# A change to a kernel

A Trainium2 kernel in raw Bass. Each change is traced through the code before it is run; then its result is given, and at the end why.

## The inputs

From the reference program:

~~~python
kernel_name = 'mk_lm_tower_d1_tok_ids768_r4_19dda6'
~~~

The reference program's inputs, by name, type and shape:

~~~text
x: int32 [8, 256]
L0_tok_embed_table: float32 [12565, 64]
L0_tok_proj_up: float32 [192, 64]
L0_attn_Wq: float32 [192, 192]
L0_attn_bq: float32 [192]
L0_attn_Wk: float32 [192, 192]
L0_attn_bk: float32 [192]
L0_attn_Wv: float32 [192, 192]
L0_attn_bv: float32 [192]
L0_ffn_Wg: float32 [192, 4]
L0_ffn_bg: float32 [4]
L0_ffn_We: float32 [4, 192, 4]
L0_ffn_be: float32 [4, 4]
L0_ffn_W1: float32 [4, 4, 192, 768]
L0_ffn_b1: float32 [4, 4, 768]
L0_ffn_W2: float32 [4, 4, 768, 192]
L0_ffn_b2: float32 [4, 4, 192]
L0_ffn_Wp: float32 [192, 192]
L0_ffn_bp: float32 [192]
L0_ffn_gamma: float32 [192]
L0_ffn_beta: float32 [192]
~~~

## The kernel

This version passes the check below. Parts that the changes do not touch are left out, as marked.

~~~python
from contextlib import ExitStack
import numpy as np
import concourse.bass as bass
from concourse import mybir
F32 = mybir.dt.float32
F16 = mybir.dt.float16
BF16 = mybir.dt.bfloat16
I32 = mybir.dt.int32
U32 = mybir.dt.uint32
ALU = mybir.AluOpType
ACT = mybir.ActivationFunctionType
AX = mybir.AxisListType
P = 128
EPS = 1e-5
def at_least(eng, sem, count):
    if isinstance(count, int) and count <= 0:
        return
    eng.wait_ge(sem, count)
def lm_tower(nc, x, table, proj, Wq, bq, Wk, bk, Wv, bv, Wg, bg, We, be, W1, b1, W2, b2, Wp, bp, gamma, beta, out):
    B, S = x.shape
    VOCAB, RANK = table.shape
    D = proj.shape[0]
    G, E = We.shape[0], We.shape[2]
    H = W1.shape[3]
    NT = B * S // P
    TOKENS = NT * P
    CB = S // P
    DR = D - P
    D1 = D + 1
    R1 = RANK + 1
    DL = D + 4 * (1 + G)
    EX = G * E
    K = 2
    HC = H // P
    C = 1 + G
# ... lines 36 to 43 left out
    DG = D // DR
    BUSY = 9
    LATE = 3
    EARLY = (B - LATE) * CB
    FULL = K * TOKENS // P // SLOTS
    AHEAD = (FULL + 1) * SLOTS - 1
    assert (CB, RANK, K) == (2, 64, 2) and HC * P == H and S == CB * P
    ROW = 2 * D
    HB = HC // 2
    x_rows = nc.dram_tensor("x_rows", [TOKENS, ROW], F32).ap()
    y_rows = nc.dram_tensor("y_rows", [K * TOKENS + SLOTS * P, D], F32).ap()
    with ExitStack() as ctx:
        def sb(name, shape, dt=F32):
            return ctx.enter_context(nc.sbuf_tensor(name, shape, dt))
        def sem(name):
            return ctx.enter_context(nc.semaphore(name))
        diff = sb("diff", [P, P])
        ident = sb("ident", [P, P])
        before = sb("before", [P, P], BF16)
# ... lines 63 to 68 left out
        fill = sb("fill", [P, SLOTS - 1])
        carry = sb("carry", [P, EX, NT])
        row_id = sb("row_id", [P, K, NT])
        dump = sb("dump", [P, ROUNDS, SLOTS])
# ... lines 73 to 82 stand in the diff
        vkqc = sb("vkqc", [D // 2, 3, 2, R1])
        M1T = sb("M1T", [P, R1])
        M2 = sb("M2", [P, DL])
        gates = sb("gates", [D // 2, 2, C, 4])
        gates_c = sb("gates_c", [D // 2, 2, 4 * C])
        gate_b = sb("gate_b", [P, C, 4])
# ... lines 89 to 96 left out
        emb = sb("emb", [P, NT, RANK])
        lowT = sb("lowT", [P, B, P])
        h2 = sb("h2", [P, NT, D])
# ... lines 100 to 116 stand in the diff
        experts_counted, experts_mm, tokens_known = (sem(n) for n in (
            "experts_counted", "experts_mm", "tokens_known"))
        lx = sb("lx", [P, NT * C, 4])
        r4 = sb("r4", [P, NT * C])
        pmax = sb("pmax", [P, NT, C])
        lx_t, lg_t = (a[:, :, :].rearrange("p (i c) e -> p i c e", c=C) for a in (lx, lg))
        pg1 = sb("pg1", [P, NT, G])
        first = sb("first", [P, NT, C, 4])
        first_v = first[:, :, :, :].rearrange("p i c e -> p (i c) e")
        pmax_v = pmax[:, :, :].rearrange("p i c -> p (i c)")
        key = sb("key", [P, NT * C, 4])
        kmax = sb("kmax", [P, NT * C])
# ... lines 129 to 132 left out
        both = sb("both", [P, NT, EX], BF16)
# ... lines 134 to 186 left out
        pA = [ctx.enter_context(nc.psum_tensor(f"pA{u}", [P, 1024], F32)) for u in range(2)]
        pX = [ctx.enter_context(nc.psum_tensor(f"pX{u}", [P, 512], F32)) for u in range(2)]
        pY = [ctx.enter_context(nc.psum_tensor(f"pY{u}", [P, 512], F32)) for u in range(2)]
# ... lines 190 to 208 stand in the diff
        ps_rank = pX[0][:, 0:NT * EX].rearrange("p (i e) -> p i e", e=EX)
        ps_tot = pX[1][:, 0:NT * EX].rearrange("p (e i) -> p e i", e=EX)
        ps_inv = pY[0][:, 0:ST]
        ps_expert_row = pY[1][0:1, 0:P]
        ps_experts = pY[1][0:1, 0:STP]
        def ps_y(i):
            banks = [pY[0], pY[1], pA[0][:, 0:512], pA[0][:, 512:1024], pA[1][:, 0:512], pA[1][:, 512:1024]]
            return banks[i // 2 % 6][:, i % 2 * D:(i % 2 + 1) * D]
        ids_in = sem("ids_in")
        gathered = [sem(f"gathered{b}") for b in range(B)]
        proj_in, vkq_in, gate_in, tail_in, b2_in, b2p_in = (sem(n) for n in (
            "proj_in", "vkq_in", "gate_in", "tail_in", "b2_in", "b2p_in"))
        consts, idle_set, warm_set = sem("consts"), sem("idle_set"), sem("warm_set")
# ... lines 222 to 238 stand in the diff
        norm2 = sem("norm2")
        gate_b_in, gmean_mm, gates_done, gates_mm = (sem(n) for n in ("gate_b_in", "gmean_mm", "gates_done", "gates_mm"))
        lg_ready, lg_exp = sem("lg_ready"), sem("lg_exp")
# ... lines 242 to 254 left out
        ys_in = [sem(f"ys_in{b}") for b in range(B)]
# ... lines 256 to 258 left out
        W1_e = W1.rearrange("g e d h -> (g e) d h")
        b1_e = b1.rearrange("g e h -> (g e) h")
        W2_e = W2.rearrange("g e (j p) d -> (g e) p j d", p=P)
# ... lines 262 to 272 stand in the diff
        block = ctx.enter_context(nc.Block())
        @block.sync
        def _(sp):
            with nc.allow_non_contiguous_dma(reason="small weights and ids"):
                sp.dma_start(ids[:, :].rearrange("p (b c) -> p b c", c=CB),
                             x.rearrange("b (p c) -> p b c", c=CB)).then_inc(ids_in, 16)
                sp.dma_start(proj_s[:, :, 0, :], proj.rearrange("(p a) r -> p a r", a=2)).then_inc(proj_in, 16)
# ... lines 280 to 284 left out
                sp.dma_start(M2[RANK:R1, 0:D], bv.rearrange("(a d) -> a d", a=1)).then_inc(vkq_in, 16)
                we = We.rearrange("g d e -> d g e")
                sp.dma_start(gates[:, :, 0, :], Wg.rearrange("(p a) e -> p a e", a=2)).then_inc(gate_in, 16)
                for a in range(2):
                    sp.dma_start(gates[:, a, 1:C, :], we.rearrange("(p a) g e -> a p g e", a=2)[a]).then_inc(gate_in, 16)
                sp.dma_start(gate_b[:, 0, :], bg.partition_broadcast(P)).then_inc(gate_b_in, 16)
                sp.dma_start(gate_b[:, 1:C, :], be.partition_broadcast(P)).then_inc(gate_b_in, 16)
# ... lines 292 to 307 left out
            for b in range(B):
                sp.wait_ge(x2_done, b + 1)
                rows = slice(CB * b, CB * b + CB)
                for twin in range(2):
                    sp.dma_start(x_store[:, rows, :].rearrange("p i (g n f) -> p i g n f", g=DG, n=2)[:, :, :, twin, :],
                                 x2[:, rows, :].rearrange("p i (g f) -> p i g f", g=DG)).then_inc(x2_out, 16)
# ... lines 314 to 325 left out
            def renew(t, v, free):
# ... lines 327 to 329 left out
                sp.sem_inc(w1_free, 1)
                with sp.If(new != old):
                    load_w1(new, v)
                    sp.wait_ge(down_mm, free)
                    sp.sem_inc(w2_free, 1)
                    load_w2(new, v)
                with sp.Else():
                    sp.sem_inc(w1_in[v], LOAD1)
                    sp.wait_ge(down_mm, free)
                    sp.sem_inc(w2_in[v], LOAD2)
# ... lines 340 to 357 left out
            sp.sem_inc(moe_done, 1)
            for b in range(B):
                sp.dma_start(ys[:, :, CB * b:CB * b + CB, :].rearrange("p k i d -> p k (i d)"),
                             y_load[:, :, CB * b:CB * b + CB, :].rearrange("k p i d -> p k (i d)")).then_inc(ys_in[b], 16)
            for b in range(B):
                sp.wait_ge(fin_done, b + 1)
                sp.dma_start(out_b[b], fin[:, CB * b:CB * b + CB, :]).then_inc(fin_out, 16)
            sp.wait_ge(fin_out, 16 * B)
        @block.gpsimd
        def _(pool):
# ... lines 368 to 371 left out
            for i in range(NT):
                pool.indirect_dma_start(emb[:, i, :], None, table, bass.IndirectOffsetOnAxis(
# ... lines 374 to 378 left out
            pool.iota(row_id[:, 1, :], [[-1, NT]], base=-1, channel_multiplier=-NT, **iota).then_inc(consts, 1)
            pool.iota(dump[:, :, :], [[0, ROUNDS], [P, SLOTS]], base=K * TOKENS, channel_multiplier=1, **iota).then_inc(consts, 1)
            pool.memset(token_of[:, ST:STP], 0).then_inc(consts, 1)
# ... lines 382 to 388 stand in the diff
            pool.wait_ge(masks, 3)
            pool.wait_ge(runs_known, 1)
            steps = [0]
            def linked(ins):
                steps[0] += 1
                ins.then_inc(pool_done, 1)
                pool.wait_ge(pool_done, steps[0])
            linked(pool.tensor_tensor(skipped[:, :], later[:, :], run[:, :], ALU.mult))
            into = step_f[:, 0:1]
            for k in range(SLOTS - 1):
                linked(pool.tensor_tensor(tile_of[:, :], into, skipped[:, k:k + 1], ALU.add))
                into = tile_of[:, :]
            linked(pool.tensor_tensor(past[:, :], tile_of[:, :].to_broadcast([P, EX]), end_e[:, :], ALU.subtract))
            linked(pool.tensor_scalar(past[:, :], past[:, :], 0.0, None, ALU.is_ge))
            width = EX // 2
            while width:
                into = past[:, 0:width] if width > 1 else expert_f[:, :]
                linked(pool.tensor_tensor(into, past[:, 0:width], past[:, width:2 * width], ALU.add))
# ... lines 407 to 409 left out
            pool.wait_ge(x2_out, 32 * B)
            def gather(t):
                u = t % SLOTS
                at_least(pool, xs_mm, t - SLOTS + 1)
# ... lines 414 to 420 left out
            for t in range(SLOTS):
                gather(t)
                pool.sem_inc(pool_passed, 1)
            pool.wait_ge(tail_in, 48)
            pool.wait_ge(x2_done, B)
# ... lines 426 to 430 left out
            for t in range(ST):
# ... lines 432 to 442 left out
                if SLOTS <= t < SLOTS + NT:
                    pool.tensor_tensor(h2[:, t - SLOTS, :], h2[:, t - SLOTS, :], bet[:, :], ALU.add).then_inc(resid, 1)
# ... lines 445 to 448 left out
        def _(act):
            def copy(dst, src, s=None):
                ins = nc.scalar.activation(dst, src, ACT.Copy)
                if s is not None:
                    ins.then_inc(s, 1)
# ... lines 454 to 457 left out
            def exponentials(lo, hi):
                act.wait_ge(lg_ready, 1 if lo == 0 else 2)
                nc.scalar.activation(lg[:, C * lo:C * hi, :], lx[:, C * lo:C * hi, :], ACT.Exp).then_inc(lg_exp, 1)
            act.wait_ge(projT_mm, 1)
            act.wait_ge(zeros, 1)
            copy(projT[:, :].rearrange("q (p a) -> q a p", a=2), ps_pr.rearrange("q (a p) -> q a p", a=2), projT_ev)
            act.wait_ge(projT_ev, 1)
            for c in range(CB):
                rows = slice(c * RANK, (c + 1) * RANK)
                copy(PT[rows, c, 0:D], projT[rows, :], PT_done)
            act.wait_ge(idle_set, 1)
            load_table(ACT.Sqrt)
            def low_turned(b):
                act.wait_ge(low_mm, b + 1)
# ... lines 472 to 478 stand in the diff
                    for m in range(3):
                        act.wait_ge(vkqT_mm, m + 1)
                        copy(vkqT[:, m, :, :], ps_w[m], vkqT_ev)
# ... lines 482 to 488 stand in the diff
                    copy(lT[0:R1, b % 2, :], ps_lT, lT_ev)
                if stage(s, 0) and s > 0:
                    low_turned(s)
                if s == B + 1:
                    exponentials(0, EARLY)
                if stage(s, 3):
                    b = s - 3
                    act.wait_ge(att_mm, b + 1)
                    copy(h2[:, CB * b:CB * b + CB, :], ps_o[:, :, 0:D])
# ... lines 498 to 506 stand in the diff
                if s < B:
                    roots(s, s + 1)
                if s == 1:
                    act.wait_ge(M2_mm, 1)
                    copy(M2[0:RANK, 0:D].rearrange("q (p a) -> q a p", a=2), ps_m2.rearrange("q (a p) -> q a p", a=2), M2_ev)
                    act.wait_ge(kq_mm, 1)
                    copy(vkqc[:, :, :, 0:RANK], ps_vkqc, kq_ev)
                    act.wait_ge(M1_mm, 1)
                    nc.scalar.activation(M1T[0:R1, :], ps_m1, ACT.Copy, scale=float(D) ** -0.5).then_inc(M1_ev, 1)
                    act.wait_ge(gates_mm, 1)
                    copy(M2[0:R1, D:DL], ps_M2g, M2_ev)
                    for c in range(CB):
                        rows = slice(c * RANK, (c + 1) * RANK)
                        copy(PT[rows, c, D:DL], ps_PTg[rows, :], PT_done)
                if s == B:
                    load_table(ACT.Exp)
                if s == B + 1:
                    load_table(ACT.Sqrt)
            roots(B + 2, B + 1)
            load_table(ACT.Exp)
            act.wait_ge(b2T_mm, 1)
            copy(b2T_m[:, :], ps_2m)
            copy(b2T_r[:, :], ps_2r, b2T_ev)
            exponentials(EARLY, NT)
            load_table(ACT.Gelu)
            act.wait_ge(b2p_mm, 1)
            copy(b2p[:, :], ps_2p, b2p_ev)
            act.wait_ge(experts_mm, 1)
            copy(expert[:, :], ps_experts)
            copy(tiles_used[:, :], end_e[0:1, EX - 1:EX], experts_known)
            row_of = row_id[:, :, :].rearrange("p k i -> p (k i)")
            act.wait_ge(consts, 9)
            for q in range(OWN // 4):
                act.wait_ge(hot_own, q * 4 // GROUP + 1)
                for m in range(q * 4, (q + 1) * 4):
                    ins = nc.scalar.activation(hot_tile[:, m, :], hot_tile[:, m, :], ACT.Copy, scale=row_of[:, m:m + 1])
                ins.then_inc(hot_row, 1)
            def body(t, u, loads):
                v = u % 2
                act.wait_ge(up_mm, t + 1)
                at_least(act, down_mm, t - 1)
                act.wait_ge(w1_in[u], loads)
                for j in range(HC):
                    ins = nc.scalar.activation(hT[v][:, j * P:(j + 1) * P], units(v, j), ACT.Gelu, bias=b1_s[u][:, j:j + 1])
                ins.then_inc(gelu_done, 1)
# ... lines 552 to 561 left out
            load_table(ACT.Sqrt)
            def turned_mix(j):
                act.wait_ge(mixT_mm, j + 1)
                at_least(act, proj_mm, j - 1)
                copy(mixT_m[:, j % 2, :], pX[j % 2][:, 0:P])
                copy(mixT_r[:, j % 2, :], pX[j % 2][0:DR + EX + 1, P:2 * P], mixT_ev)
# ... lines 568 to 570 left out
            def root(i):
                act.wait_ge(squared, i + 1)
                nc.scalar.activation(sd3_s[:, i:i + 1], ss3[:, i:i + 1], ACT.Sqrt, bias=eps_w[:, i:i + 1],
                                     scale=0.25 / D).then_inc(sd3, 1)
            for i in range(NT + 3):
# ... lines 576 to 579 left out
                if i >= 3:
                    root(i - 3)
        @block.vector
        def _(dve):
            made = [0]
            def link(ins):
                made[0] += 1
# ... lines 587 to 593 stand in the diff
            nc.vector.memset(carry[:, :, :], 1.0)
            nc.vector.memset(unit[:, :], 1.0)
            nc.vector.memset(least[:, :], 0.0)
            nc.vector.memset(idle[:, :], 1.0).then_inc(idle_set, 1)
            nc.vector.memset(mean_w[:, :], 1.0 / D)
            link(nc.vector.memset(lh[:, :, :, RANK:R1], 1.0))
# ... lines 600 to 604 left out
            nc.vector.tensor_copy(proj_s[:, :, 1, :], proj_s[:, :, 0, :]).then_inc(proj_twice, 1)
            nc.vector.tensor_scalar(before[:, :], diff[:, :], 0.0, -1.0, ALU.is_gt, ALU.add).then_inc(masks, 1)
            dve.wait_ge(consts, 2)
            nc.vector.tensor_scalar(step_i[:, 1:2], step_i[:, 0:1], 2, None, ALU.arith_shift_right)
            link(nc.vector.tensor_scalar(step_i[:, 2:3], step_i[:, 0:1], SLOTS - 1, None, ALU.bitwise_and))
            link(nc.vector.tensor_copy(step_f[:, :], step_i[:, 1:3]))
# ... lines 611 to 644 stand in the diff
                V.tensor_tensor(lx[:, rows, :], lg[:, rows, :], r4[:, rows].unsqueeze(2).to_broadcast([P, N, 4]),
                                ALU.subtract).then_inc(lg_ready, 1)
            def top(chosen, best, prob, n, keys, kbest):
                link(V.tensor_reduce(best, prob, AX.X, ALU.max))
                link(V.tensor_tensor(chosen, prob, best.unsqueeze(2).to_broadcast([P, n, 4]), ALU.is_equal))
                link(V.tensor_tensor(keys, chosen, rank4[:, :].unsqueeze(1).to_broadcast([P, n, 4]), ALU.mult))
                link(V.tensor_reduce(kbest, keys, AX.X, ALU.max))
                return V.tensor_tensor(chosen, keys, kbest.unsqueeze(2).to_broadcast([P, n, 4]), ALU.is_equal)
            def pick(lo, hi):
                rows, tiles, n = slice(C * lo, C * hi), slice(lo, hi), hi - lo
                N = C * n
                dve.wait_ge(lg_ready, 1 if lo == 0 else 2)
                link(V.scalar_tensor_tensor(out=key[:, rows, :], in0=lx[:, rows, :], scalar=0.0,
                                            in1=rank4[:, :].unsqueeze(1).to_broadcast([P, N, 4]),
                                            op0=ALU.is_equal, op1=ALU.mult))
                link(V.tensor_reduce(kmax[:, rows], key[:, rows, :], AX.X, ALU.max))
                link(V.tensor_tensor(first_v[:, rows, :], key[:, rows, :], kmax[:, rows].unsqueeze(2).to_broadcast([P, N, 4]),
                                     ALU.is_equal))
                link(V.scalar_tensor_tensor(out=pg2[:, tiles, :], in0=first[:, tiles, 0, :], scalar=LOWEST,
                                            in1=lx_t[:, tiles, 0, :], op0=ALU.mult, op1=ALU.add))
                link(top(second[:, tiles, :], gmax2[:, tiles], pg2[:, tiles, :], n, key[:, 0:n, :], kmax[:, 0:n]))
                for k, group in enumerate((first[:, tiles, 0, :], second[:, tiles, :])):
                    ins = V.tensor_tensor(sel[:, k, tiles, :].rearrange("p i (g e) -> p i g e", g=G),
                                          group.unsqueeze(3).to_broadcast([P, n, G, E]), first[:, tiles, 1:C, :], ALU.mult)
                link(ins)
                return V.tensor_tensor(both[:, tiles, :], sel[:, 0, tiles, :], sel[:, 1, tiles, :], ALU.add)
            for s in range(STEPS):
                if stage(s, 3):
# ... lines 673 to 690 stand in the diff
                        dve.wait_ge(consts, 9)
# ... lines 692 to 723 stand in the diff
            dve.wait_ge(lg_exp, 2)
            V.tensor_reduce(r4[:, :], lg[:, :, :], AX.X, ALU.add)
            dve.wait_ge(counted, 1)
            link(V.tensor_tensor_scan(upto[:, :, :].rearrange("p e i -> p (e i)"),
                                      carry[:, :, :].rearrange("p e i -> p (e i)"),
                                      ps_tot.rearrange("p e i -> p (e i)"), 0.0, ALU.mult, ALU.add))
            link(V.scalar_tensor_tensor(out=count_i[:, 0, :], in0=upto[:, :, NT - 1], scalar=float(P - 1), in1=least[:, :],
                                        op0=ALU.add, op1=ALU.max))
            link(V.tensor_scalar(count_i[:, 1, :], count_i[:, 0, :], 7, None, ALU.arith_shift_right))
            tiles_e = count_i[:, 1, :]
            link(V.tensor_tensor_scan(end_e[:, :], unit[:, :], tiles_e, 0.0, ALU.mult, ALU.add))
            V.tensor_tensor(base_e[:, :], end_e[:, :], tiles_e, ALU.subtract).then_inc(ends_known, 1)
            dve.wait_ge(ends_known, 1)
            V.tensor_tensor(run_i[:, 0, :], end_e[:, EX - 1:EX].to_broadcast([P, SLOTS - 1]), fill[:, :], ALU.add)
            link(V.scalar_tensor_tensor(out=upto[:, :, :], in0=base_e[:, :].unsqueeze(2).to_broadcast([P, EX, NT]),
                                        scalar=float(P), in1=upto[:, :, :], op0=ALU.mult, op1=ALU.add))
            V.tensor_scalar(run_i[:, 1, :], run_i[:, 0, :], 2, None, ALU.arith_shift_right)
            link(V.tensor_tensor(place[:, :, :], ps_rank, upto[:, :, :].rearrange("p e i -> p i e"), ALU.add))
            V.tensor_scalar(steps_loaded[:, :], end_e[0:1, EX - 1:EX], float(AHEAD), None, ALU.max)
            V.tensor_copy(run[:, :], run_i[:, 1, :]).then_inc(runs_known, 1)
            link(V.tensor_tensor(placed[:, :, :, :], sel[:, :, :, :],
                                 place[:, :, :].unsqueeze(1).to_broadcast([P, K, NT, EX]), ALU.mult))
            V.tensor_tensor_scan(run_end[:, :], unit[:, 0:SLOTS - 1], run[:, :], 0.0, ALU.mult, ALU.add)
            V.tensor_scalar(run_step[:, :], run[:, :], -float(SLOTS), 1.0, ALU.mult, ALU.add)
            with nc.allow_low_precision(reason="whole numbers, one of them not zero"):
                link(V.tensor_reduce(slot_i[:, :], placed[:, :, :, :].rearrange("p k i e -> p (k i) e"), AX.X, ALU.add))
# ... lines 750 to 755 left out
            def one_hots(hots, numbers, lo, hi):
                shape = [P, hi - lo, hots.shape[2]]
                return V.tensor_tensor(hots[:, lo:hi, :], lane[:, 0:shape[2]].unsqueeze(1).to_broadcast(shape),
                                       numbers[:, lo:hi].unsqueeze(2).to_broadcast(shape), ALU.is_equal)
            def hot_lanes(lo, hi):
                one_hots(hot_lane, slot_h, lo, hi).then_inc(hot, hi - lo)
            link(V.tensor_tensor(beyond[:, :, :], slot_p[:, :].unsqueeze(1).to_broadcast(pairs),
                                 run_end[:, :].unsqueeze(2).to_broadcast(pairs), ALU.is_ge))
            V.tensor_tensor(beyond[:, :, :], beyond[:, :, :], run_step[:, :].unsqueeze(2).to_broadcast(pairs),
                            ALU.mult).then_inc(pos_step, 1)
            hot_lanes(0, GROUP)
            dve.wait_ge(pos_step, 1)
            V.tensor_reduce(moved[:, :], beyond[:, :, :].rearrange("p k m -> p m k"), AX.X, ALU.add).then_inc(pos_step, 1)
            dve.wait_ge(pos_step, 2)
            V.scalar_tensor_tensor(out=step_h[:, :], in0=slot_p[:, :], scalar=float(SLOTS), in1=moved[:, :],
                                   op0=ALU.mult, op1=ALU.add).then_inc(steps_known, 1)
            dve.wait_ge(steps_known, 1)
            one_hots(hot_tile, step_h, 0, GROUP).then_inc(hot_own, 1)
            for lo in range(GROUP, K * NT, GROUP):
                one_hots(hot_tile, step_h, lo, lo + GROUP).then_inc(hot_own, 1)
                if lo == GROUP:
                    hot_lanes(lo, lo + GROUP)
            dve.wait_ge(hot_own, K * NT // GROUP)
            V.tensor_tensor(hot_tile[:, OWN:K * NT, :], hot_tile[:, OWN:K * NT, :],
                            row_id[:, :, :].rearrange("p k i -> p (k i)")[:, OWN:K * NT].unsqueeze(2).to_broadcast(
                                [P, K * NT - OWN, ST]), ALU.mult).then_inc(hot_late, 1)
            for lo in range(2 * GROUP, K * NT, GROUP // 2):
                hot_lanes(lo, lo + GROUP // 2)
            dve.wait_ge(inv_mm, 1)
            V.tensor_scalar(inv[:, 0, :], ps_inv, 0.0, float(TOKENS), ALU.is_lt, ALU.mult)
            link(V.tensor_scalar(inv[:, 1, :], ps_inv, -1.0, None, ALU.mult))
            link(V.tensor_tensor(inv[:, 1, :], inv[:, 1, :], ps_inv, ALU.max))
            V.tensor_scalar(token_of[:, 0:ST], inv[:, 1, :], -1.0, 0.0, ALU.add, ALU.max).then_inc(tokens_known, 1)
            V.tensor_scalar(inv[:, 2, :], inv[:, 1, :], 0.5, None, ALU.is_gt)
            link(V.tensor_tensor(inv[:, 3, :], inv[:, 1, :], inv[:, 0, :], ALU.add))
            spare = dump[:, :, :].rearrange("p a b -> p (a b)")
            link(V.scalar_tensor_tensor(out=inv[:, 3, :], in0=inv[:, 3, :], scalar=-1.0, in1=spare,
                                        op0=ALU.add, op1=ALU.subtract))
            link(V.tensor_tensor(inv[:, 3, :], inv[:, 3, :], inv[:, 2, :], ALU.mult))
            V.tensor_tensor(dest_of[:, :], inv[:, 3, :], spare, ALU.add).then_inc(routed, 1)
            def turned(t, v):
                dve.wait_ge(xs_mm, t + 1)
                at_least(dve, up_mm, t - 1)
                for n in range(2):
                    ins = V.tensor_copy(xs[v][:, :, n * DR:(n + 1) * DR], pX[n][:, 0:D].rearrange("p (g t) -> p g t", g=DG))
                ins.then_inc(xs_ev, 1)
            turned(0, 0)
            link(V.reciprocal(pmax_v, r4[:, :]))
            link(V.tensor_tensor(pg1[:, :, :], second[:, :, :], lg_t[:, :, 0, :], ALU.mult))
# ... lines 805 to 818 left out
            def body(t, u, i):
# ... lines 820 to 823 left out
                V.tensor_copy(yo[u][:, :], pY[0][:, 0:D]).then_inc(y_half, 1)
                dve.wait_ge(y_half, t + 1)
                V.tensor_tensor(yo[u][:, :], pY[1][:, 0:D], yo[u][:, :], ALU.add).then_inc(y_ev, 1)
# ... lines 827 to 830 left out
            for n, w, rows in weights:
                ins = V.bn_stats(stats_w[rows, n, 0:6], w)
            link(ins)
            for n, w, rows in weights:
                ins = V.bn_aggr(stats_w[rows, n, 6:8], stats_w[rows, n, 0:6])
            link(ins)
            for n, w, rows in weights:
                ins = V.tensor_scalar(w, w, stats_w[rows, n, 6:7], None, ALU.subtract)
            ins.then_inc(centred, 1)
# ... lines 840 to 848 left out
            def mix(i):
                dve.wait_ge(ys_in[i // CB], 16)
                V.scalar_tensor_tensor(out=mixw[:, i, 0:D], in0=ys[:, 1, i, :], scalar=ratio[:, i:i + 1],
                                       in1=ys[:, 0, i, :], op0=ALU.mult, op1=ALU.add).then_inc(mix_done, 1)
            def scaled_down(i):
                dve.wait_ge(proj_mm, i + 1)
                V.scalar_tensor_tensor(out=fin[:, i, :], in0=ps_y(i), scalar=rs3[:, i:i + 1], in1=gam[:, :],
                                       op0=ALU.mult, op1=ALU.mult).then_inc(z_done, 1)
            def residual(b):
                tiles = slice(CB * b, CB * b + CB)
                dve.wait_ge(z_done, CB * b + CB)
                V.tensor_tensor(fin[:, tiles, :], fin[:, tiles, :], h2[:, tiles, :], ALU.add).then_inc(fin_done, 1)
            def step(ins, meanwhile):
                made[0] += 1
                ins.then_inc(dve_done, 1)
                count = made[0]
                meanwhile()
                dve.wait_ge(dve_done, count)
            def nothing():
                pass
            def roots_of(lo, hi, first_gap=nothing, second_gap=nothing, third_gap=nothing, last_gap=nothing):
                tiles = slice(lo, hi)
                dve.wait_ge(sd3, hi)
                V.scalar_tensor_tensor(out=ve3[:, tiles], in0=ss3[:, tiles], scalar=0.25 / D, in1=eps_w[:, tiles],
                                       op0=ALU.mult, op1=ALU.add)
                step(V.reciprocal(rs3[:, tiles], sd3_s[:, tiles]), first_gap)
                step(V.tensor_tensor(tn3[:, tiles], rs3[:, tiles], ve3[:, tiles], ALU.mult), second_gap)
                step(V.tensor_tensor(tn3[:, tiles], tn3[:, tiles], sd3_s[:, tiles], ALU.add), third_gap)
                step(V.reciprocal(rs3[:, tiles], tn3[:, tiles]), last_gap)
# ... lines 878 to 911 left out
        def _(pe):
# ... lines 913 to 915 left out
            def fill_idle(count, tile):
                for _ in range(count):
                    pe.matmul(pX[0][:, 0:P], tile, tile, start=True, stop=True)
# ... lines 919 to 923 left out
            for a in range(2):
                mm = pe.transpose(ps_pr[:, a * D // 2:(a + 1) * D // 2],
                                  proj_s[:, a, :, :].rearrange("p c r -> p (c r)"), half)
            mm.then_inc(projT_mm, 1)
            for a in range(2):
                mm = pe.matmul(ps_mean, mean_w[:, :], proj_s[:, a, 0, :], start=(a == 0), stop=(a == 1))
            mm.then_inc(mean_mm, 1)
# ... lines 931 to 937 stand in the diff
                            mm = pe.transpose(ps_w[m][:, c, a * D // 2:(a + 1) * D // 2], vkq[:, m, a, c:D:2], half)
                    mm.then_inc(vkqT_mm, 1)
                pe.wait_ge(gate_in, 48)
                pe.wait_ge(Pc_done, 1)
                for a in range(2):
                    mm = pe.matmul(ps_gmean, mean_w[:, :], gates[:, a, :, :].rearrange("p c e -> p (c e)"),
                                   start=(a == 0), stop=(a == 1))
                mm.then_inc(gmean_mm, 1)
            def halves(out_ap, lhsT, rhs):
                for c in range(2):
                    mm = pe.matmul(out_ap, lhsT(c), rhs(c), start=(c == 0), stop=(c == 1))
                return mm
            def products_of_weights():
                pe.wait_ge(Pc_done, 1)
                pe.wait_ge(vkqT_ev, 3)
                halves(ps_m2, lambda c: Pc[:, c, :], lambda c: vkqT[:, 0, c, :]).then_inc(M2_mm, 1)
                for m in range(3):
                    for a in range(2):
                        mm = halves(ps_vkqc[:, m, a, :], lambda c: vkqT[:, m, c, a * D // 2:(a + 1) * D // 2],
                                    lambda c: Pc[:, c, :])
                mm.then_inc(kq_mm, 1)
# ... lines 959 to 962 left out
                halves(ps_M2g, lambda a: vkqc[:, 0, a, :], lambda a: gates_c[:, a, :])
                halves(ps_PTg, lambda a: proj_s[:, a, :, :].rearrange("p c r -> p (c r)"),
                       lambda a: gates_c[:, a, :]).then_inc(gates_mm, 1)
            def low_turn(b):
                pe.wait_ge(gathered[b], 16 * CB)
                at_least(pe, low_ev, b)
# ... lines 969 to 974 stand in the diff
                    b = s - 2
                    q = b % 2
                    if b == 0:
# ... lines 978 to 984 stand in the diff
                    at_least(pe, lT_ev, b)
                    for c in range(CB):
                        mm = pe.transpose(ps_lT[:, c * P:(c + 1) * P], lh[:, q, c, :], ident[:, :])
                    mm.then_inc(lT_mm, 1)
                if stage(s, 0) and s > 0:
# ... lines 990 to 992 left out
                if stage(s, 3):
                    b = s - 3
                    q = b % 2
                    pe.wait_ge(bb_ev, b + 1)
# ... lines 997 to 1027 stand in the diff
            pe.transpose(ps_2r, b2_s[:, P:D], ident[0:EX, 0:EX]).then_inc(b2T_mm, 1)
            pe.wait_ge(b2T_ev, 1)
            two(ps_2p, b2T_m[:, :], b2T_r[:, :], Wp_m[:, :], Wp_r[0:DR, :]).then_inc(b2p_mm, 1)
            pe.wait_ge(picked, 1)
# ... lines 1032 to 1037 left out
            for m in range(K * NT):
# ... lines 1039 to 1043 left out
                mm = pe.matmul(ps_inv, hot_lane[:, m, :], hot_tile[:, m, :], start=(m == 0), stop=(m == K * NT - 1))
            mm.then_inc(inv_mm, 1)
            def keep_busy(scratch, count=BUSY):
                for _ in range(count):
                    pe.matmul(scratch, ident[:, :], ident[:, :], start=True, stop=True)
            keep_busy(pA[1][:, 0:P])
            half_rows = [slice(n * DR, (n + 1) * DR) for n in range(2)]
            def turn(t, u, loads):
                pe.wait_ge(tok_in[u], loads)
                at_least(pe, xs_ev, t)
                pe.sem_inc(pe_passed, 1)
                for g in range(DG):
                    for n, rows in enumerate(half_rows):
                        mm = pe.transpose(pX[n][:, g * DR:(g + 1) * DR], xg[u][rows, g * P:(g + 1) * P], ident[rows, rows])
                mm.then_inc(xs_mm, 1)
            def up(t, u, loads):
# ... lines 1060 to 1062 left out
                at_least(pe, gelu_done, t - 1)
                pe.sem_inc(pe_passed, 1)
                for g in range(DG):
                    for j in range(HB):
                        for n, rows in enumerate(half_rows):
                            mm = pe.matmul(units(v, n * HB + j), W1_s[u][rows, g, j * P:(j + 1) * P], xs[v][rows, g, :],
                                           start=(g == 0 and j == 0), stop=(g == DG - 1), skip_group_check=True)
                mm.then_inc(up_mm, 1)
            def down(t, u, loads):
# ... lines 1072 to 1074 left out
                at_least(pe, y_ev, t)
                pe.sem_inc(pe_passed, 1)
                for j in range(HC):
                    for n, rows in enumerate(half_rows):
                        mm = pe.matmul(pY[n][:, 0:D], hT[v][rows, j * P:(j + 1) * P], W2_s[u][rows, j, :],
                                       start=(j == 0), stop=(j == HC - 1))
                mm.then_inc(down_mm, 1)
            turn(0, 0, 16)
            keep_busy(pA[1][:, 0:P], 2)
# ... lines 1084 to 1099 left out
            with pe.Fori(FULL, ROUNDS) as i:
                for u in range(SLOTS):
# ... lines 1102 to 1106 left out
                    with pe.Else():
                        keep_busy(pA[1][:, 0:P], 2)
            pe.wait_ge(moe_done, 1)
            keep_busy(pA[1][:, 0:P], 12)
            for i in range(NT + 1):
                if i < NT:
# ... lines 1113 to 1115 left out
                    pe.transpose(pX[i % 2][0:DR + EX + 1, P:2 * P], mixw[:, i, P:D + EX + 1], ident[:, :]).then_inc(mixT_mm, 1)
# ... lines 1117 to 1140 left out
~~~

## The check

Each version is built for the chip and then run in the instruction-level simulator with its race detector on. The run must end, and the outputs must be finite and agree with the reference within bounds. A version can fail by a data race, a semaphore race, a deadlock, NaN or inf, wrong values, a read of memory that it has not written, or a refusal by the build. The simulator fills memory that was never written with NaN and refuses most reads of bytes that still belong to an earlier tile. The race detector takes semaphore waits and drains, with what follows from them, as order. Queue order serves between TensorE's matmuls and transposes, except in the row-tile case below; on another engine it does not order a compute instruction's write after an earlier compute instruction's read, whatever the distance. It also counts as data races, when nothing orders them, two engines on one PSUM bank and 32-partition quadrant, reads included; two matmuls from different row tiles of one tiling mode into one bank and quadrant; and two Pool instructions in which different Q7 cores both read or both write the same 16 partitions, the cores being counted from each operand's start partition. A wait on an engine's compute instruction covers its earlier compute instructions. Most reads of SBUF or PSUM bytes last written under another tensor's name are refused, padding included.

## Change 1, to the kernel above

~~~diff
--- before.py
+++ after.py
@@ -73,10 +73,9 @@
         ids = sb("ids", [P, NT], I32)
         proj_s = sb("proj_s", [D // 2, 2, 2, RANK])
         projT = sb("projT", [P, D])
-        PcT = sb("PcT", [P, CB, D])
+        Q2 = sb("Q2", [P, P])
         PT = sb("PT", [P, CB, DL])
         Pc = sb("Pc", [D // 2, 2, RANK])
-        pmean = sb("pmean", [P, 8])
         mean_w = sb("mean_w", [D // 2, D // 2])
         vkq = sb("vkq", [D // 2, 3, 2, D1])
         vkqT = sb("vkqT", [D // 2, 3, 2, D])
@@ -100,17 +99,21 @@
         lh = sb("lh", [P, 2, CB, R1])
         lT = sb("lT", [P, 2, CB * P])
         gram = sb("gram", [P, 2, R1])
-        gv = sb("gv", [P, 2, DL])
+        gx = sb("gx", [P, 2, R1])
         bb = sb("bb", [P, 2, DL])
         x2 = sb("x2", [P, NT, D])
         raw = sb("raw", [P, NT, 4 * C])
-        mu2, rs2 = sb("mu2", [P, NT]), sb("rs2", [P, NT])
-        stats = sb("stats", [P, 2, CB, 6])
-        mv = sb("mv", [P, 3 + LATE, CB, 2])
-        ve = sb("ve", [P, 3 + LATE, CB])
-        sd = sb("sd", [P, 3 + LATE, CB])
-        rs = sb("rs", [P, 3 + LATE, CB])
-        tn = sb("tn", [P, 3 + LATE, CB])
+        STEPS = B + 3
+        lq = sb("lq", [P, CB, RANK])
+        stats = sb("stats", [P, CB, 6])
+        mv = sb("mv", [P, 2, STEPS, CB, 2])
+        ve, sd, rs, tn = (sb(n, [P, 2, STEPS, CB]) for n in ("ve", "sd", "rs", "tn"))
+        def of_steps(a, s):
+            if s < B:
+                return a[:, 0:2 if stage(s, 3) else 1, s, :]
+            return a[:, 1, B:STEPS, :]
+        def second_roots(lo, hi):
+            return rs[:, 1, 3 + lo // CB:3 + hi // CB, :].rearrange("p s c -> p (s c)")
         lg = sb("lg", [P, NT * C, 4])
         runs_known, steps_known, pos_step = (sem(n) for n in ("runs_known", "steps_known", "pos_step"))
         hot_own, hot_row, hot_late = sem("hot_own"), sem("hot_row"), sem("hot_late")
@@ -190,19 +193,20 @@
         def units(v, j):
             return pA[v][:, 512 * (j // HB) + j % HB * P:512 * (j // HB) + (j % HB + 1) * P]
         ps_low = pX[1][:, 0:P]
-        ps_hc = pA[0][:, 512:512 + CB * D].rearrange("p (c d) -> p c d", c=CB)
+        ps_t = pA[1][:, 512 + P:512 + 2 * P].rearrange("p (c r) -> p c r", c=CB)
+        ps_q = pA[0][:, 512:512 + RANK]
         ps_lT = pA[1][0:R1, 0:CB * P]
         ps_g = pX[0][0:R1, 0:R1]
-        ps_v = pX[0][0:R1, P:P + DL]
+        ps_x = pX[0][0:R1, P:P + R1]
         ps_b = pY[0][0:R1, 0:DL]
-        ps_o = pY[1][:, 0:CB * DL].rearrange("p (c d) -> p c d", c=CB)
+        ps_o = pA[0][:, :].rearrange("p (c d) -> p c d", c=CB)[:, :, 0:DL]
         ps_pr = pA[1][:, 0:D]
         ps_mean = pA[1][0:D // 2, 512:512 + RANK]
         ps_w = [ps[0:D // 2, 0:2 * D].rearrange("p (b n) -> p b n", b=2) for ps in (pX[0], pY[0], pY[1])]
         ps_m2 = pY[1][0:RANK, 0:D]
         ps_vkqc = pY[0][0:D // 2, 0:6 * RANK].rearrange("p (m a r) -> p m a r", m=3, a=2)
-        ps_gmean = pA[1][0:D // 2, 512 + P:512 + P + 4 * C]
-        ps_M2g, ps_PTg = pA[1][0:R1, 512 + 2 * P:512 + 2 * P + 4 * C], pA[1][:, 512 + 3 * P:512 + 3 * P + 4 * C]
+        ps_gmean = pA[0][0:D // 2, P:P + 4 * C]
+        ps_M2g, ps_PTg = pA[0][0:R1, 2 * P:2 * P + 4 * C], pA[0][:, 3 * P:3 * P + 4 * C]
         ps_m1 = pY[1][0:R1, 0:R1]
         ps_2m, ps_2r = pY[0][:, D:D + EX], pY[0][0:DR, D + EX:D + 2 * EX]
         ps_2p = pY[1][0:EX, 0:D]
@@ -222,17 +226,17 @@
         dve_done = sem("dve_done")
         masks = sem("masks")
         zeros, PT_done = sem("zeros"), sem("PT_done")
-        projT_mm, projT_ev, mean_mm, PcT_done, Pc_done = (sem(n) for n in (
-            "projT_mm", "projT_ev", "mean_mm", "PcT_done", "Pc_done"))
+        projT_mm, projT_ev, mean_mm, Q_mm, Pc_done = (sem(n) for n in (
+            "projT_mm", "projT_ev", "mean_mm", "Q_mm", "Pc_done"))
         vkqT_mm, vkqT_ev, M2_mm, M2_ev, kq_mm, kq_ev, M1_mm, M1_ev, kq_bias = (sem(n) for n in (
             "vkqT_mm", "vkqT_ev", "M2_mm", "M2_ev", "kq_mm", "kq_ev", "M1_mm", "M1_ev", "kq_bias"))
         b2T_mm, b2T_ev, b2p_mm, b2p_ev = (sem(n) for n in ("b2T_mm", "b2T_ev", "b2p_mm", "b2p_ev"))
         low_mm, low_ev = sem("low_mm"), sem("low_ev")
-        h_mm, h_read, l_done = sem("h_mm"), sem("h_read"), sem("l_done")
+        Q_done, t_mm, t_read, l_done = sem("Q_done"), sem("t_mm"), sem("t_read"), sem("l_done")
         var12, sd12 = sem("var12"), sem("sd12")
         lT_mm, lT_ev = sem("lT_mm"), sem("lT_ev")
         gram_mm, gram_ev = sem("gram_mm"), sem("gram_ev")
-        gv_mm, gv_ev = sem("gv_mm"), sem("gv_ev")
+        gx_mm, gx_ev = sem("gx_mm"), sem("gx_ev")
         bb_mm, bb_ev = sem("bb_mm"), sem("bb_ev")
         att_mm, h2_ev, x2_done = sem("att_mm"), sem("h2_ev"), sem("x2_done")
         x2_out = sem("x2_out")
@@ -262,11 +266,8 @@
         x_store = x_rows.rearrange("(p i) d -> p i d", i=NT)
         y_load = y_rows[0:K * TOKENS, :].rearrange("(k p i) d -> k p i d", k=K, i=NT)
         out_b = out.rearrange("b (p c) d -> b p c d", c=CB)
-        STEPS = B + 3
         def stage(s, off):
             return 0 <= s - off < B
-        def norms(s):
-            return slice(0, 2 if stage(s, 3) else 1) if s < B else slice(3, 3 + LATE)
         def tiles_in_use(eng):
             eng.wait_ge(experts_known, 1)
             return eng.value_load(tiles_used[0:1, 0:1], min_val=FULL * SLOTS, max_val=ST)
@@ -382,7 +383,8 @@
             for i in range(NT):
                 if i % CB == 0:
                     pool.wait_ge(norm2, i // CB + 1)
-                ins = pool.tensor_scalar(x2[:, i, 0:D], h2[:, i, :], mu2[:, i:i + 1], rs2[:, i:i + 1], ALU.subtract, ALU.mult)
+                ins = pool.tensor_scalar(x2[:, i, 0:D], h2[:, i, :], mv[:, 1, 3 + i // CB, i % CB, 0:1],
+                                         rs[:, 1, 3 + i // CB, i % CB:i % CB + 1], ALU.subtract, ALU.mult)
                 if i % CB == CB - 1:
                     ins.then_inc(x2_done, 1)
             pool.wait_ge(ends_known, 1)
@@ -472,7 +474,7 @@
                 copy(lowT[:, b, :], ps_low, low_ev)
             def roots(s, count):
                 act.wait_ge(var12, count)
-                nc.scalar.activation(sd[:, norms(s), :], ve[:, norms(s), :], ACT.Sqrt).then_inc(sd12, 1)
+                nc.scalar.activation(of_steps(sd, s), of_steps(ve, s), ACT.Sqrt).then_inc(sd12, 1)
             low_turned(0)
             for s in range(STEPS):
                 if s == 0:
@@ -482,7 +484,7 @@
                 if stage(s, 2):
                     b = s - 2
                     act.wait_ge(gram_mm, b + 1)
-                    at_least(act, gv_mm, b - 1)
+                    at_least(act, gx_mm, b - 1)
                     copy(gram[0:R1, b % 2, :], ps_g, gram_ev)
                     act.wait_ge(lT_mm, b + 1)
                     at_least(act, att_mm, b - 1)
@@ -498,9 +500,9 @@
                     copy(raw[:, CB * b:CB * b + CB, :], ps_o[:, :, D:DL], h2_ev)
                 if stage(s, 2):
                     b = s - 2
-                    act.wait_ge(gv_mm, b + 1)
+                    act.wait_ge(gx_mm, b + 1)
                     at_least(act, bb_mm, b - 1)
-                    copy(gv[0:R1, b % 2, :], ps_v, gv_ev)
+                    copy(gx[0:R1, b % 2, :], ps_x, gx_ev)
                     act.wait_ge(bb_mm, b + 1)
                     at_least(act, att_mm, b - 1)
                     copy(bb[0:R1, b % 2, :], ps_b, bb_ev)
@@ -587,7 +589,7 @@
                 ins.then_inc(dve_done, 1)
                 dve.wait_ge(dve_done, made[0])
             nc.vector.memset(warm[:, :], 1.0).then_inc(warm_set, 1)
-            for buffer in (PcT, PT, M1T, M2, lT, gram, gv, bb):
+            for buffer in (Q2, PT, M1T, M2, lT, gram, gx, bb):
                 ins = nc.vector.memset(buffer[:], 0.0)
             ins.then_inc(zeros, 1)
             nc.vector.memset(ones[:, :], 1.0)
@@ -611,34 +613,31 @@
             for k in range(1, SLOTS):
                 ins = nc.vector.tensor_scalar(later[:, k - 1:k], step_f[:, 1:2], float(k), None, ALU.is_ge)
             ins.then_inc(masks, 1)
-            dve.wait_ge(projT_ev, 1)
-            link(nc.vector.bn_stats(pmean[:, 0:6], projT[:, :]))
-            link(nc.vector.bn_aggr(pmean[:, 6:8], pmean[:, 0:6]))
-            for c in range(CB):
-                rows = slice(c * RANK, (c + 1) * RANK)
-                ins = nc.vector.tensor_scalar(PcT[rows, c, :], projT[rows, :], pmean[rows, 6:7], None, ALU.subtract)
-            ins.then_inc(PcT_done, 1)
             dve.wait_ge(mean_mm, 1)
             nc.vector.tensor_tensor(Pc[:, :, :], proj_s[:, :, 0, :], ps_mean.unsqueeze(1).to_broadcast([D // 2, 2, RANK]),
                                     ALU.subtract).then_inc(Pc_done, 1)
+            dve.wait_ge(Q_mm, 1)
+            for c in range(CB):
+                rows = slice(c * RANK, (c + 1) * RANK)
+                ins = nc.vector.tensor_scalar(Q2[rows, rows], ps_q[rows, :], 1.0 / D, None, ALU.mult)
+            ins.then_inc(Q_done, 1)
             dve.wait_ge(vkq_in, 112)
             nc.vector.tensor_copy(vkqc[:, :, :, RANK:R1], vkq[:, :, :, D:D1]).then_inc(kq_bias, 1)
-            def root_input(n, ready):
-                nc.vector.tensor_scalar(ve[:, n, :], mv[:, n, :, 1], EPS, 0.25, ALU.add, ALU.mult).then_inc(ready, 1)
-            def newton(n):
-                link(nc.vector.tensor_tensor(tn[:, n, :], rs[:, n, :], ve[:, n, :], ALU.mult))
-                return nc.vector.tensor_tensor(tn[:, n, :], tn[:, n, :], sd[:, n, :], ALU.add)
-            def inverse_root(n, root, count):
+            def root_input(s, ready):
+                variances = mv[:, 0:2 if stage(s, 3) else 1, s, :, 1] if s < B else mv[:, 1, B:STEPS, :, 1]
+                nc.vector.tensor_scalar(of_steps(ve, s), variances, EPS, 0.25, ALU.add, ALU.mult).then_inc(ready, 1)
+            def inverse_root(s, root, count):
                 dve.wait_ge(root, count)
-                link(nc.vector.reciprocal(rs[:, n, :], sd[:, n, :]))
-                link(newton(n))
-                link(nc.vector.reciprocal(rs[:, n, :], tn[:, n, :]))
+                link(nc.vector.reciprocal(of_steps(rs, s), of_steps(sd, s)))
+                link(nc.vector.tensor_tensor(of_steps(tn, s), of_steps(rs, s), of_steps(ve, s), ALU.mult))
+                link(nc.vector.tensor_tensor(of_steps(tn, s), of_steps(tn, s), of_steps(sd, s), ALU.add))
+                link(nc.vector.reciprocal(of_steps(rs, s), of_steps(tn, s)))
             V = nc.vector
             def exponents(lo, hi, n):
                 rows = slice(C * lo, C * hi)
                 N = C * (hi - lo)
                 lg_v = lg[:, rows, :].rearrange("p (i c) e -> p i (c e)", c=C)
-                link(V.tensor_tensor(lg_v, raw[:, lo:hi, :], rs2[:, lo:hi].unsqueeze(2).to_broadcast([P, hi - lo, 4 * C]), ALU.mult))
+                link(V.tensor_tensor(lg_v, raw[:, lo:hi, :], second_roots(lo, hi).unsqueeze(2).to_broadcast([P, hi - lo, 4 * C]), ALU.mult))
                 link(V.tensor_tensor(lg_v, lg_v, gate_b[:, :, :].rearrange("p c e -> p (c e)").unsqueeze(1).to_broadcast(
                     [P, hi - lo, 4 * C]), ALU.add))
                 link(V.tensor_reduce(r4[:, rows], lg[:, rows, :], AX.X, ALU.max))
@@ -673,18 +672,17 @@
                     b = s - 3
                     dve.wait_ge(h2_ev, b + 1)
                     for c in range(CB):
-                        ins = V.bn_stats(stats[:, 1, c, :], h2[:, CB * b + c, :])
+                        ins = V.bn_stats(stats[:, c, :], h2[:, CB * b + c, :])
                 if stage(s, 0):
-                    dve.wait_ge(h_mm, s + 1)
-                    for c in range(CB):
-                        ins = V.bn_stats(stats[:, 0, c, :], ps_hc[:, c, :])
-                    ins.then_inc(h_read, 1)
-                    dve.wait_ge(h_read, s + 1)
+                    dve.wait_ge(t_mm, s + 1)
+                    V.tensor_tensor(lq[:, :, :], ps_t, emb[:, CB * s:CB * s + CB, :], ALU.mult).then_inc(t_read, 1)
+                    dve.wait_ge(t_read, s + 1)
+                    ins = V.tensor_reduce(mv[:, 0, s, :, 1], lq[:, :, :], AX.X, ALU.add)
                 else:
                     link(ins)
                 if s >= B:
                     for c in range(CB):
-                        ins = V.bn_aggr(mv[:, 3 + s - B, c, :], stats[:, 1, c, :])
+                        ins = V.bn_aggr(mv[:, 1, s, c, :], stats[:, c, :])
                     link(ins)
                     if s == B:
                         dve.wait_ge(gate_b_in, 32)
@@ -692,32 +690,24 @@
                         exponents(0, EARLY, 1)
                         link(pick(0, EARLY))
                     continue
-                ns = norms(s)
-                for n in range(ns.start, ns.stop):
+                if stage(s, 3):
                     for c in range(CB):
-                        ins = V.bn_aggr(mv[:, n, c, :], stats[:, n, c, :])
+                        ins = V.bn_aggr(mv[:, 1, s, c, :], stats[:, c, :])
                 link(ins)
-                root_input(ns, var12)
-                inverse_root(ns, sd12, s + 1)
+                root_input(s, var12)
+                inverse_root(s, sd12, s + 1)
+                if stage(s, 3):
+                    dve.sem_inc(norm2, 1)
                 b = s
                 at_least(dve, lT_mm, b - 1)
-                for c in range(CB):
-                    ins = V.tensor_scalar(lh[:, b % 2, c, 0:RANK], emb[:, CB * b + c, :], rs[:, 0, c:c + 1], None, ALU.mult)
-                ins.then_inc(l_done, 1)
-                if stage(s, 3):
-                    tiles = slice(CB * (s - 3), CB * (s - 2))
-                    V.tensor_copy(mu2[:, tiles], mv[:, 1, :, 0])
-                    link(V.tensor_copy(rs2[:, tiles], rs[:, 1, :]))
-                    dve.sem_inc(norm2, 1)
+                V.tensor_tensor(lh[:, b % 2, :, 0:RANK], emb[:, CB * b:CB * b + CB, :],
+                                rs[:, 0, s, :].unsqueeze(2).to_broadcast([P, CB, RANK]), ALU.mult).then_inc(l_done, 1)
                 if s == 0:
                     dve.wait_ge(gmean_mm, 1)
                     V.tensor_tensor(gates_c[:, :, :], gates[:, :, :, :].rearrange("p a c e -> p a (c e)"),
                                     ps_gmean.unsqueeze(1).to_broadcast([D // 2, 2, 4 * C]), ALU.subtract).then_inc(gates_done, 1)
-            ns = norms(B + 2)
-            root_input(ns, var12)
-            inverse_root(ns, sd12, B + 1)
-            V.tensor_copy(mu2[:, EARLY:NT].rearrange("p (b c) -> p b c", c=CB), mv[:, ns, :, 0])
-            link(V.tensor_copy(rs2[:, EARLY:NT].rearrange("p (b c) -> p b c", c=CB), rs[:, ns, :]))
+            root_input(B + 2, var12)
+            inverse_root(B + 2, sd12, B + 1)
             dve.sem_inc(norm2, LATE)
             exponents(EARLY, NT, 2)
             pick(EARLY, NT).then_inc(picked, 1)
@@ -931,7 +921,6 @@
             fill_idle(3, ident[:, :])
             def turn_weights():
                 pe.wait_ge(vkq_in, 112)
-                pe.wait_ge(PcT_done, 1)
                 for m in range(3):
                     for c in range(2):
                         for a in range(2):
@@ -969,6 +958,10 @@
                 pe.transpose(ps_low, emb[:, CB * b:CB * b + CB, :].rearrange("p c r -> p (c r)"),
                              ident[:, :]).then_inc(low_mm, 1)
             low_turn(0)
+            pe.wait_ge(Pc_done, 1)
+            for a in range(2):
+                mm = pe.matmul(ps_q, proj_s[:, a, :, :].rearrange("p c r -> p (c r)"), Pc[:, a, :], start=(a == 0), stop=(a == 1))
+            mm.then_inc(Q_mm, 1)
             fill_idle(1, warm[:, :])
             for s in range(STEPS):
                 if stage(s, 2):
@@ -978,7 +971,7 @@
                         pe.wait_ge(vkqT_ev, 1)
                     pe.wait_ge(l_done, b + 1)
                     at_least(pe, gram_ev, b)
-                    at_least(pe, gv_ev, b)
+                    at_least(pe, gx_ev, b)
                     for c in range(CB):
                         mm = pe.matmul(ps_g, lh[:, q, c, :], lh[:, q, c, :], start=(c == 0), stop=(c == CB - 1))
                     mm.then_inc(gram_mm, 1)
@@ -997,31 +990,34 @@
                     pe.wait_ge(lT_ev, b + 1)
                     at_least(pe, h2_ev, b)
                     for c in range(CB):
-                        pe.matmul(ps_o[:, c, :], lowT[:, b, :], PT[:, c, :], start=True, stop=False)
+                        rows = slice(c * RANK, (c + 1) * RANK)
+                        pe.matmul(ps_o[:, c, :], lowT[rows, b, :], PT[rows, c, :], start=True, stop=False)
+                    for c in range(CB):
                         mm = pe.matmul(ps_o[:, c, :], lT[:, q, c * P:(c + 1) * P], bb[:, q, :], start=False, stop=True)
                     mm.then_inc(att_mm, 1)
                 if stage(s, 2):
                     b = s - 2
                     if b == 0:
-                        pe.wait_ge(M2_ev, 2)
                         pe.wait_ge(M1_ev, 1)
                     pe.wait_ge(gram_ev, b + 1)
-                    pe.matmul(ps_v, gram[:, b % 2, :], M2[:, :], start=True, stop=True).then_inc(gv_mm, 1)
+                    pe.matmul(ps_x, gram[:, b % 2, :], M1T[:, :], start=True, stop=True).then_inc(gx_mm, 1)
                 if stage(s, 0):
                     b = s
                     pe.wait_ge(low_ev, b + 1)
                     if b == 0:
-                        pe.wait_ge(PcT_done, 1)
-                    at_least(pe, h_read, b)
-                    pe.matmul(ps_hc, lowT[:, b, :], PcT[:, :, :], start=True, stop=True).then_inc(h_mm, 1)
+                        pe.wait_ge(Q_done, 1)
+                    at_least(pe, t_read, b)
+                    pe.matmul(ps_t, lowT[:, b, :], Q2[:, :], start=True, stop=True).then_inc(t_mm, 1)
                 if s == 0:
                     turn_weights()
                 if s == 1:
                     products_of_weights()
                 if stage(s, 2):
                     b = s - 2
-                    pe.wait_ge(gv_ev, b + 1)
-                    pe.matmul(ps_b, M1T[:, :], gv[:, b % 2, :], start=True, stop=True).then_inc(bb_mm, 1)
+                    if b == 0:
+                        pe.wait_ge(M2_ev, 2)
+                    pe.wait_ge(gx_ev, b + 1)
+                    pe.matmul(ps_b, gx[:, b % 2, :], M2[:, :], start=True, stop=True).then_inc(bb_mm, 1)
             pe.wait_ge(b2_in, 48)
             pe.wait_ge(h2_ev, B)
             pe.transpose(ps_2m, b2_s[:, 0:P], ident[0:EX, 0:EX])
~~~

### Trace

1. Hunks in order.
- SBUF: PcT, pmean, gv, mu2 and rs2 go. Q2 [128,128], gx [128,2,65] and lq [128,2,64] come. mv, ve, sd, rs and tn gain a per-step axis.
- PSUM: ps_t in pA[1] bank 1, columns 128:256 of it. ps_q in pA[0] bank 1. ps_x replaces ps_v in pX[0]. ps_o moves from pY[1] to both banks of pA[0]. ps_gmean, ps_M2g and ps_PTg move to pA[0] bank 0.
- Semaphores: Q_mm, Q_done, t_mm, t_read, gx_mm and gx_ev replace PcT_done, h_mm, h_read, gv_mm and gv_ev.
- STEPS moves up; `norms` becomes `of_steps`.
- Pool: x2 takes its scalars from mv and rs.
- ACT: `roots` indices, gx copy.
- DVE: Q2 in the set-up; variance by product and reduce; the copies to mu2 and rs2 go.
- PE: Q product, ps_t, ps_o by row halves, gx before M2. The waits on projT_ev (DVE) and PcT_done (PE) go.

2. Sizes. RANK = 64, CB = 2, R1 = 65. `half_rows` cover the 128 rows in two parts of DR, so DR = 64 and D = 192. DL = 192 + 4C is at most one bank for any C the old ps_o could hold (two of DL fitted 512). New ps_o rows have stride 512, so c=0 is bank 0 and c=1 bank 1. PcT alone frees 1536 bytes and gv shrinks; space is no question.

3. Is the variance algebra right? `pe.matmul(ps_q, proj_s[...], Pc[:, a, :])` gives out[(c r), r'] = sum over d of proj[d,r]·Pc[d,r']. Pc sums to zero over d, so this equals PcᵀPc. Both copies of r hold it, since proj_s holds proj twice. `Q2[rows, rows]` = ps_q·1/D on the two diagonal blocks. ps_t[p,(c r)] = (e_c Q)[r]; times emb and summed over r gives the biased variance, which is what bn_aggr gave. The mean is not needed for the first norm, because M1, M2 and the like use the centred weights. Values agree.

4. Q2's order. It is in the memset tuple in place of PcT; the memsets are followed by `link(nc.vector.memset(lh...))`, whose wait covers them before the Q2 writes. PE reads after `pe.wait_ge(Q_done, 1)`, and the increment on the second block write covers the first. Off-diagonal blocks are zero, so no NaN.

5. Set-up deadlock? PE order: low_turn(0) waits gathered[0], then Pc_done, then the Q product. DVE needs mean_mm, issued before low_turn(0), gives Pc_done, then waits Q_mm. ACT's projT, PT and low_turned(0) need only PE and early DVE memsets. Then t(0) needs low_ev 1 and Q_done 1, both reachable. turn_weights follows t(0) as it followed h(0). No cycle.

6. What did the removed waits order? PcT_done implied projT_ev, so ACT had finished reading ps_pr in pA[1] bank 0. The next visible writer of that bank is ps_lT at s=2, after `pe.wait_ge(vkqT_ev, 1)`; ACT issues that increment after the ps_pr copy, and it covers it. turn_weights itself writes pX[0], pY[0] and pY[1]. DVE's projT_ev wait guarded only pmean and PcT, both gone.

7. pA[1] bank 1: ps_mean, then ps_t. DVE reads ps_mean to make Pc; PE waits Pc_done before Q and therefore before ps_t. ps_t trips: s=0 `at_least(pe, t_read, 0)` is empty; s=1 needs t_read 1; s=B-1 needs B-1. The increment sits on the tensor_tensor that reads ps_t. No collision with ps_lT, which is in bank 0.

8. pA[0]. ps_q is read by DVE, closed by Q_done. ps_gmean is read by DVE before gates_done; M2g and PTg at s=1 read gates_c, whose wait is in lines left out (959–962) but which the unchanged product needs anyway. ACT reads M2g and PTg at s=1; ps_o first writes at s=3 after bb_ev 1, a later ACT instruction, so those reads and the PT writes are covered. Later trips: `at_least(pe, h2_ev, b)`, with h2_ev on the second of the two ACT reads. After the loop `pe.wait_ge(h2_ev, B)` precedes the expert use of pA[0].

9. Row tiles. `lowT[rows, b, :]` and `PT[rows, c, :]` both start at partition 0 or 64, so the operands match. Row tile 0 always writes bank 0 and tile 64 bank 1, which never puts two row tiles of one mode into one bank. The lT matmuls are in the full mode, so they are not row tiles of the same mode; keep_busy and `units` already mix both modes in pA[1] bank 0. The two open accumulation groups lie in different banks; the Trainium skill on PSUM states that a first matmul clears only its own bank's bits. The halves dropped were zero rows of PT, so the sum is unchanged.

10. gx. ps_x = gramᵀ·M1T and gram is symmetric; ps_b = gxᵀ·M2 = M1Tᵀ·gram·M2, as before. Rows 65:128 of gx are memset and ACT waited `zeros`. gx buffer reuse: b=2 waits bb_mm 1. ps_g against ps_x in pX[0]: gram_ev b+1 before ps_x, gx_ev b before the next ps_g. M2_ev 2 now stands before the first ps_b; ACT delivers it at s=1.

11. DVE loop. s=0: wait t_mm 1, product, wait t_read 1, reduce into mv[:,0,0,:,1], link, root_input. s=3: bn_stats first; the wait on t_read 4 covers it, so bn_aggr reads finished stats; the link on the last bn_aggr covers the reduce. Is lq rewritten before the earlier reduce read it? That link closes it. At s≥B the else-branch links bn_stats. emb is ordered through gathered, low_mm, low_ev and t_mm. One PSUM operand only in the product.

12. Step indexing. s<3 gives [P,1,2]; 3≤s<B gives [P,2,2]; B+2 gives [P,3,2] from B:STEPS. var12 reaches B, then B+1, matching `roots(B + 2, B + 1)`. Batch b is normalised at step b+3; Pool and second_roots use 3+b. norm2 rises after the linked last reciprocal, so mean and rs are complete; per-step slots are never rewritten. DVE writes of rs[:,0:2,s,:] name different bytes from Pool's step.

13. Forecast: no fault found in the printed lines. The riskiest new access is ps_o by row halves in two banks, closed by each half keeping its own bank and by the h2_ev and bb_ev waits. The version should pass.

Verdict before the run: it passes the check (chance of passing: 88 in 100).

### Result

The version passed the check.

## Why change 1 passed

A near version failed with a data race:

~~~text
PsumBankConflict: PSUM bank conflict (core 0): DVE READ(pX1) and the earlier PE WRITE(pX1) both use PSUM bank 5, partitions 0-31, and nothing orders them: the earlier instruction is PE instruction #35 and engine DVE is only synchronized with PE instructions through #20.
Prior Instruction I-2949 :  PE Matmult wait:S[low_ev]>=1 out=[dt.float32@pX1_set:[[512, 128], [1, 128]]] in=[dt.float32@ident_set:[[128, 128], [1, 128]], dt.float32@emb_set+128:[[1024, 128], [1, 128]]] start_tensor_calc=True stop_tensor_calc=True is_transpose=True tile_size=(128, 128) tile_position=(0, 0)  update:S[low_mm]++1
[cut]
~~~

From that version to this one:

~~~diff
--- before.py
+++ after.py
@@ -194,5 +194,5 @@
             return pA[v][:, 512 * (j // HB) + j % HB * P:512 * (j // HB) + (j % HB + 1) * P]
         ps_low = pX[1][:, 0:P]
-        ps_t = pX[1][:, P:2 * P].rearrange("p (c r) -> p c r", c=CB)
+        ps_t = pA[1][:, 512 + P:512 + 2 * P].rearrange("p (c r) -> p c r", c=CB)
         ps_q = pA[0][:, 512:512 + RANK]
         ps_lT = pA[1][0:R1, 0:CB * P]
@@ -206,6 +206,6 @@
         ps_m2 = pY[1][0:RANK, 0:D]
         ps_vkqc = pY[0][0:D // 2, 0:6 * RANK].rearrange("p (m a r) -> p m a r", m=3, a=2)
-        ps_gmean = pA[1][0:D // 2, 512 + P:512 + P + 4 * C]
-        ps_M2g, ps_PTg = pA[1][0:R1, 512 + 2 * P:512 + 2 * P + 4 * C], pA[1][:, 512 + 3 * P:512 + 3 * P + 4 * C]
+        ps_gmean = pA[0][0:D // 2, P:P + 4 * C]
+        ps_M2g, ps_PTg = pA[0][0:R1, 2 * P:2 * P + 4 * C], pA[0][:, 3 * P:3 * P + 4 * C]
         ps_m1 = pY[1][0:R1, 0:R1]
         ps_2m, ps_2r = pY[0][:, D:D + EX], pY[0][0:DR, D + EX:D + 2 * EX]
~~~

The place most easily broken is the PSUM bank of `ps_t`. DVE reads it after `t_mm`, and PE waits for that read only before the next product, at `at_least(pe, t_read, b)`. Any other PE write into the same bank in between collides, unless another wait orders it after that read.

The near version showed this with `ps_t` in pX[1] beside `ps_low`. The message names a transpose that waits on low_ev>=1 and reads emb+128, which is `low_turn(1)`. It waits for `gathered[1]` and `low_ev`, never for `t_read`. The DVE read is likely that of s=0, since the read of s=1 waits for t_mm 2, which comes after that transpose. Disjoint columns do not help: the message counts by bank and partitions, and the Trainium skill's PSUM page likewise says a different address in the same bank and quadrant still collides.

This version puts `ps_t` in bank 1 of pA[1] and moves `ps_gmean`, `ps_M2g` and `ps_PTg` to pA[0]. That second move is needed too: `turn_weights` issues the gmean product after the first `ps_t` product, with `Pc_done` and not `t_read` before it (that mix: not run). Among the printed lines of this phase only `ps_mean` then shares the bank, and PE waits `Pc_done`, raised by its DVE reader, before Q and `ps_t`.

On a chip. No chip run of this version is shown, and a pass in the simulator leaves that open.

The trace in hindsight. The forecast was right. Step 7 decided it, listing the tenants of the `ps_t` bank and closing each; step 8 closed the new places of the gate products. Step 13 ranked `ps_o` as riskiest, while the near run failed at the placement of `ps_t`.

Step 6 is incomplete in "turn_weights itself writes pX[0], pY[0] and pY[1]": it also writes `ps_gmean`, in bank 0 of pA[0]. The pA[1] conclusion stands.

Step 8 rested partly on left-out lines, the wait before the products that read `gates_c`. The pass settles for the simulator that doubt and the row-half question of step 9.

To carry over. When a PSUM result read by another engine is moved, list every PE write into the new bank between its product and the reader's release. A wait that guards only the next product of the same name does not guard a neighbour in other columns.
